# A change to a kernel

A Trainium2 kernel in raw Bass. Each change is traced through the code before it is run; then its result is given, and at the end why.

## The inputs

The reference program's inputs, by name, type and shape:

~~~text
L0_attn_x: float32 [2, 2048, 256]
L0_attn_norm_w: float32 [256]
L0_attn_in_proj_w: float32 [1024, 256]
L0_attn_conv_w: float32 [512, 4]
L0_attn_conv_b: float32 [512]
L0_attn_x_proj_w: float32 [48, 512]
L0_attn_dt_proj_w: float32 [512, 16]
L0_attn_dt_proj_b: float32 [512]
L0_attn_A_log: float32 [512, 16]
L0_attn_D: float32 [512]
L0_attn_out_proj_w: float32 [256, 512]
L0_ffn_w1_w: float32 [1024, 256]
L0_ffn_w1_s: float32 [1024]
L0_ffn_w2_w: float32 [1024, 256]
L0_ffn_w2_s: float32 [1024]
L0_ffn_h1_w: float32 [1024, 1024]
L0_ffn_h1_s: float32 [1024]
L0_ffn_h2_w: float32 [1024, 1024]
L0_ffn_h2_s: float32 [1024]
L0_ffn_w3_w: float32 [256, 1024]
L0_ffn_w3_s: float32 [256]
~~~

## The kernel

This version passes the check below. Parts that the changes do not touch are left out, as marked.

~~~python
from contextlib import ExitStack
import concourse.bass as bass
from concourse import mybir
ALU = mybir.AluOpType
ACT = mybir.ActivationFunctionType
AX = mybir.AxisListType
F32 = mybir.dt.float32
F32R = mybir.dt.float32r
I32 = mybir.dt.int32
P = 128
T = 256
TT = T // P
# ... lines 13 to 15 left out
class Steps:
    def __init__(self, sem, names):
        self.sem, self.names = sem, list(names)
        self.per_chunk = len(self.names)
    def at(self, chunk, name):
        return chunk * self.per_chunk + (2 * self.per_chunk + self.names.index(name) + 1)
    def piece(self, chunk, index):
        return chunk * (16 * self.per_chunk) + index * 16 + (2 * self.per_chunk + 1) * 16
def build(nc, x, in_proj, x_proj, dt_proj, out_proj, w1, w2, h1, h2, w3, cols, w3_s, out):
# ... lines 25 to 29 left out
    DT, KM, HM = DI // P, DM // P, HID // P
# ... lines 31 to 33 left out
    at, col_at = 0, {}
    for name, width in (("conv_w", DT * CONV), ("conv_b", DT), ("dt_b", DT), ("D", DT), ("A_log", DT * N),
                        ("norm_w", KM), ("w1_s", HM), ("w2_s", HM), ("h1_s", HM), ("h2_s", HM)):
# ... lines 37 to 42 left out
    with ctx:
# ... lines 44 to 47 left out
        def sem(name):
            return ctx.enter_context(nc.semaphore(name))
# ... lines 50 to 82 left out
        all_stats = sb("stats", [P, 3, TT, 6])
# ... lines 84 to 91 left out
        S = [sb(f"S{i}", [P, DT, T]) for i in range(3)]
# ... lines 93 to 97 left out
        first_decay = sb("first_decay", [P, N, DT])
        carried = sb("carried", [P, N, DT])
        zeros = sb("zeros", [P, DT])
        xt = sb("xt", [P, TT, DM])
        o = sb("o", [P, TT, DM])
        x1_both = sb("x1", [P, 2, TT, DM])
        x1 = [x1_both[:, i, :, :] for i in range(2)]
        xf_hi = sb("xf_hi", [P, KM, T], F32R)
        Rw = sb("Rw", [P, HM, T])
        Ghi = sb("Ghi", [P, HM, T], F32R)
        Glo = sb("Glo", [P, HM, T], F32R)
        xf_lo = sb("xf_lo", [P, KM, T], F32R)
        xfT_hi, xfT_lo = xf_hi[:, :, :], xf_lo[:, :, :]
        mr = [sb(f"mr{i}", [P, 2, TT]) for i in range(2)]
        tsm = sb("tsm", [P, 12, TT])
        fsm = sb("fsm", [P, 6, TT])
        SC = HID
        w_piece = sb("w_piece", [P, 2 * P])
        STAGES = [(w, src, k) for w, src, n in ((w_1, w1, KM), (w_2, w2, KM), (w_h1, h1, HM), (w_h2, h2, HM))
                  for k in range(n)] + [(w_3, w3, k) for k in range(0, HM, SC // DM)]
        inexact = sb("inexact", [1, 1])
        some_inexact = sb("some_inexact", [1, 1], I32)
        LAYER_PIECES = HM * HM // 2
        TAIL_PIECES = 2 * HM + LAYER_PIECES
        END_PIECES = LAYER_PIECES + TT * HM
        dA = [pb(f"dA{i}", [P, 2, T]) for i in range(2)]
        sT = [pb(f"sT{i}", [P, DI]) for i in range(TT)]
        hP = [pb(f"hP{i}", [P, 2, T]) for i in range(2)]
        fP = [pb(f"fP{i}", [P, 2, T]) for i in range(2)]
        def c_(name, i, n=1):
            return col[:, col_at[name] + i:col_at[name] + i + n]
        B_ORDER = [(i + HM // 4) % (HM // 2) for i in range(HM // 2)]
        ahead_vec = Steps(sem("ahead_vec"), ["x_stats", "x_aggr"])
        head_vec = Steps(sem("head_vec"),
                         ["z0", "z1", "tap0", "tap1", "tap2",
                          "sum", "res", "delta"])
        scan_vec = Steps(sem("scan_vec"),
                         [f"{k}{n}" for n in range(N) for k in ("d01_", "d23_")])
        acc_vec = Steps(sem("acc_vec"), [f"y{t}_{n}" for n in range(N) for t in range(TT)])
# ... lines 137 to 143 stand in the diff
        decay_act = Steps(sem("decay_act"), [f"{k}{n}" for n in range(N) for k in ("e01_", "e23_")])
        carry_act = Steps(sem("carry_act"), [f"h{n}" for n in range(N)])
        tail_act = Steps(sem("tail_act"),
# ... lines 147 to 154 stand in the diff
                        ["yT0", "yT1", "out", "xfT"] + [f"a{i}" for i in range(HM // 2)] + [f"b{i}" for i in B_ORDER]
                        + [f"h1_{m}" for m in range(HM)])
        end_pe = Steps(sem("end_pe"), [f"h2_{m}" for m in range(HM)] + ["w3"])
        head_pool = Steps(sem("head_pool"), ["first_rate", "X"])
        ROOT = ["minus", "w", "h", "g", "s", "sw", "n", "r", "nmr"]
        head_ln = Steps(sem("head_ln"), ["minus", "w1", "v", "w", "h", "g", "s", "sw", "n", "r", "nmr", "mr"])
        tail_ln = Steps(sem("tail_ln"), [f"{s}_{k}" for s in "ox" for k in ROOT])
        end_ln = Steps(sem("end_ln"), ROOT)
        carry_pool = Steps(sem("carry_pool"), ["low", "high"])
        scan_pool = Steps(sem("scan_pool"), [f"{k}{n}" for n in range(N) for k in ("product", "dBu")])
        tail_pool = Steps(sem("tail_pool"), ["x1", "lo0_1", "lo0_0"])
        end_pool = Steps(sem("end_pool"), ["lo1_0", "lo1_1", "lo2_0", "lo2_1", "out", "sum"])
        xh_in = Steps(sem("xh_in"), ["dma"] * 15 + ["landed"])
        xt_in = Steps(sem("xt_in"), ["dma"] * 15 + ["landed"])
        b_stored = Steps(sem("b_stored"), ["dma"] * 15 + ["landed"])
        b_in = [Steps(sem(f"b_in{i}"), range(LOADS // 2)) for i in range(2)]
        out_stored = Steps(sem("out_stored"), ["dma"] * 15 + ["landed"])
        tail_piece_in = Steps(sem("tail_piece_in"), range(TAIL_PIECES))
        tail_piece_used = Steps(sem("tail_piece_used"), range(TAIL_PIECES))
        end_piece_in = Steps(sem("end_piece_in"), range(END_PIECES))
        end_piece_used = Steps(sem("end_piece_used"), range(END_PIECES))
        M = range(HM)
        last_pe = Steps(sem("last_pe"),
                        ["yT0", "yT1", "out0", "out1"] + [f"e2_{m}" for m in M[:7]] + ["xfT", "e2_7", "e3"]
                        + [f"{k}{m}" for m in M for k in "ab"] + [f"f1_{m}" for m in M] + [f"f2_{m}" for m in M]
                        + ["f3_0", "f3_1"])
        last_act = Steps(sem("last_act"),
                         ["o_base", "e1_low", "e1_hi_low", "e1_mid", "e1_hi_mid"]
                         + [f"e1_{k}{m}" for m in (6, 7) for k in "gh"] + ["e2_g0", "e2_h0", "o_norm"]
                         + [f"e2_{k}{m}" for m in (1, 2, 3) for k in "gh"] + ["xf"]
                         + [f"e2_{k}{m}" for m in (4, 5, 6) for k in "gh"] + ["xf_hi", "e2_g7", "e2_h7", "ab_g0"]
                         + [s for m in M[1:] for s in (f"ab_g{m}", f"ab_h{m - 1}")] + ["ab_h7"]
                         + [f"f{i}_{k}{m}" for i in (1, 2) for m in M for k in "gh"])
        last_vec = Steps(sem("last_vec"),
                         ["y_d0", "y_d1", "yz0", "yz1", "e1_lo6", "e1_lo7", "o_add", "o_stats", "o_aggr", "e2_lo0",
                          "x1", "x_stats", "x_aggr"] + [f"e2_lo{m}" for m in range(1, 7)] + ["xf_lo", "e2_lo7", "ab_p0"]
                         + [s for m in M[1:] for s in (f"ab_p{m}", f"ab_lo{m - 1}")]
                         + ["ab_lo7", "e_scaled", "e_stats", "e_aggr", "f1_lo0", "f1_lo1", "e_norm", "e_sum"]
# ... lines 193 to 221 left out
        staging = [Rw[:, i * HM // 2:(i + 1) * HM // 2, :].rearrange("p a b -> p (a b)") for i in range(2)]
# ... lines 223 to 227 left out
        STAGE_BUF = [s % 7 if s < 20 else s - 20 for s in range(S_COUNT)]
        STAGE_USE = [STAGE_BUF[:s].count(STAGE_BUF[s]) for s in range(S_COUNT)]
        ON_POOL = (3, 4, 5, 6, 7)
        ROUND_AT = {0: (12,), 1: (13,), 2: (14,), 3: (15,), 4: (16,), 5: (17,), 6: (18,), 7: (19,), 10: (20,), 15: (21,)}
        MARK_AT = {0: (9,), 1: (10,), 2: (11,), 4: (12,), 5: (13,), 6: (14,), 7: (15,), 8: (16,), 9: (17,), 10: (18,),
                   11: (19,), 12: (20,), 18: (21,)}
        FIRST_BODY = 9
        counts = fP[0][0:1, :, :].rearrange("p a b -> p (a b)")
        def start(eng, *steps):
            for s in steps:
                eng.sem_inc(s.sem, 2 * s.per_chunk)
        def iterate(engine, body):
            body(0, 0, 0, scan=True, head=True)
            body(1, 1, 1, scan=True, head=True, tail=True)
            for c in range(2, CHUNKS - 1):
                body(c, c % 2, c % 3, scan=True, head=True, tail=True, end=True,
                     seq_start=(c % PER_SEQ == 0), head_seq_start=((c + 1) % PER_SEQ == 0))
            body(CHUNKS - 1, 1, (CHUNKS - 1) % 3, scan=True, tail=True, end=True)
        HALVES = 2 * N
        def rows_ahead(c, hs, late):
            return ([c + 1] if c < 2 and hs == 3 else []) + ([c + 2] if 1 <= c < CHUNKS - 2 and hs == late else [])
        def stages_at(c, hs, table):
            return table.get(hs, ()) if isinstance(c, int) and c == 0 else ()
        def slot(third, n):
            return (n + third) % 3
        def slot_before(c, n):
            return (c, n - 3) if n >= 3 else (c - 1, n - 3 + N)
        USES = (["yT0", "yT1", "out"] + [f"h2_{m}" for m in range(2, HM)] + ["xfT", "w3"] + [f"a{i}" for i in range(HM // 2)]
                + [f"b{i}" for i in B_ORDER] + [f"h1_{m}" for m in range(HM)])
        def ring(par, use):
            return fP[(par + USES.index(use)) % 2]
        def last_reader(c, use, tail=True, end=True):
            def reader(c, name):
                if name[:2] == "yT":
                    return tail_vec, c - 1, f"yz{name[2]}"
                if name == "out":
                    return tail_vec, c - 1, "o_add"
                if name == "xfT":
                    return tail_vec, c - 1, "xf_lo"
# ... lines 267 to 273 stand in the diff
            assert len(USES) % 2 == 1
            at = USES.index(use) - 2
            while at >= 0:
                of_end = USES[at] == "w3" or USES[at].startswith("h2")
                if end if of_end else tail:
                    return reader(c, USES[at])
                at -= 2
            return reader(c - 1, USES[at + len(USES)])
        def bank_h2(gp, m):
            return hP[m] if m < 2 else ring(gp, f"h2_{m}")
        LAST = CHUNKS - 1
        def is_last(f):
            return isinstance(f, int) and f == LAST - 1
        LAST_USES = ([f"e2_{m}" for m in M[:7]] + ["xfT", "e2_7"] + [f"{k}{m}" for m in M for k in "ab"]
                     + [f"f1_{m}" for m in M] + [f"f2_{m}" for m in M])
        LAST_BANKS = ([sT[t][:, :].rearrange("p (a b) -> p a b", a=2) for t in range(TT)]
                      + [dA[i][:, :, :] for i in range(2)])
        def last_bank(use):
            return LAST_BANKS[LAST_USES.index(use) % 4]
        def last_free(use):
            i = LAST_USES.index(use) - 4
            if i < 0:
                return (last_vec, "o_add") if i >= -2 else (last_vec, "yz1")
            name = LAST_USES[i]
            if name == "xfT":
                return last_vec, "xf_lo"
            if name[0] == "b":
                return last_vec, f"ab_p{name[1]}"
            if name[0] == "a":
                return last_act, f"ab_g{name[1]}"
            return last_act, f"{name[:3]}h{name[3]}"
        def last_hi(second, k):
            return last_set[2 + k // DT][:, k % DT, :] if second else Ghi[:, k, :]
        def last_lo(second, k):
            return last_set[k // DT][:, k % DT, :] if second else Glo[:, k, :]
        e_out, f_out = e_sp[:, 0:2, :], e_sp[:, 2:4, :]
        block = ctx.enter_context(nc.Block())
        @block.sync
        def _(sp):
# ... lines 313 to 353 left out
            def body(c, par, third, scan=False, head=False, tail=False, end=False, prepare=False,
# ... lines 355 to 370 left out
                if tail:
                    with sp.If(some_lo[0] != 0):
                        if end:
                            for t in range(TT):
                                with sp.Fori(0, HM) as k:
                                    sp.wait_ge(end_piece_used.sem,
                                               end_piece_used.at(c - 2, 0) - 1 + LAYER_PIECES + t * HM + k)
                                    sp.dma_start(w_piece[:, :], w3.rearrange("(k p) n -> k p n", p=P)[k])\
# ... lines 379 to 395 left out
                if end:
                    sp.wait_ge(end_pool.sem, end_pool.at(c - 2, "sum"))
# ... lines 398 to 402 left out
            def stream_end(g):
# ... lines 404 to 408 left out
                for t in range(TT):
                    with sp.Fori(0, HM) as k:
                        sp.wait_ge(end_piece_used.sem, end_piece_used.at(g, 0) - 1 + LAYER_PIECES + t * HM + k)
                        sp.dma_start(w_piece[:, :], w3.rearrange("(k p) n -> k p n", p=P)[k])\
# ... lines 413 to 435 left out
        def _(pool):
            start(pool, last_pool, last_ln, head_ln, tail_ln, end_ln, head_pool, carry_pool, scan_pool, tail_pool, end_pool)
# ... lines 438 to 448 left out
            def root(steps, c, names, w, g, s, r):
# ... lines 450 to 453 left out
                pool.tensor_tensor(r, w, half, ALU.mult).then_inc(steps.sem, 1)
                pool.tensor_tensor(g, w, half, ALU.pow).then_inc(steps.sem, 1)
                pool.wait_ge(steps.sem, steps.at(c, g_))
                pool.tensor_tensor(s, g, g, ALU.mult).then_inc(steps.sem, 1)
                pool.wait_ge(steps.sem, steps.at(c, s_))
                pool.tensor_tensor(s, s, r, ALU.mult).then_inc(steps.sem, 1)
# ... lines 460 to 462 left out
                pool.tensor_tensor(r, s, g, ALU.mult).then_inc(steps.sem, 1)
                pool.wait_ge(steps.sem, steps.at(c, r_))
            def normal(steps, c, mark, mv, sm, row):
                w, g, s, m = (sm[:, i, :] for i in range(row + 2, row + 6))
                names = [mark + k for k in ROOT]
                pool.tensor_tensor(m, mv[:, :, 0], minus_one, ALU.mult).then_inc(steps.sem, 1)
                pool.tensor_tensor(w, mv[:, :, 1], ln_eps, ALU.add).then_inc(steps.sem, 1)
                root(steps, c, names[1:8], w, g, s, sm[:, row, :])
                pool.tensor_tensor(sm[:, row + 1, :], m, sm[:, row, :], ALU.mult).then_inc(steps.sem, 1)
            def front(c, par, third, n):
# ... lines 473 to 482 left out
                pool.tensor_tensor(s[:, :, :], X[par][:, :, :], row[:, None, :].broadcast_to([P, DT, T]),
                                   ALU.mult).then_inc(scan_pool.sem, 1)
                pool.wait_ge(scan_pool.sem, scan_pool.at(c, f"product{n}"))
                pool.tensor_tensor(s[:, :, 0], s[:, :, 0], carried[:, n, :], ALU.add).then_inc(scan_pool.sem, 1)
            def carry_in(c, half, first):
# ... lines 488 to 494 left out
                def decayed():
# ... lines 496 to 498 left out
                    pool.tensor_tensor(carried[:, rows, :], carry[:, rows, :], first_decay[:, rows, :],
                                       ALU.mult).then_inc(carry_pool.sem, 1)
# ... lines 501 to 511 left out
            def head_factors(h):
                    w, g, s, m = hsm[:, 4:6, :], hsm[:, 6:8, :], hsm[:, 8:10, :], hsm[:, 10, :]
                    rows = hsm[:, 0:4, :].rearrange("p (a b) t -> p a b t", b=2)
                    pool.tensor_tensor(m, hmv[:, :, 0], minus_one, ALU.mult).then_inc(head_ln.sem, 1)
                    pool.tensor_tensor(w[:, 0, :], hmv[:, :, 1], ln_eps, ALU.add).then_inc(head_ln.sem, 1)
                    pool.tensor_tensor(w[:, 1, :], hmv[:, :, 1], both_scale, ALU.mult).then_inc(head_ln.sem, 1)
# ... lines 518 to 520 left out
                    pool.tensor_tensor(rows[:, :, 1, :], m[:, None, :].broadcast_to([P, 2, TT]), rows[:, :, 0, :],
                                       ALU.mult).then_inc(head_ln.sem, 1)
            def head_step(h, hp, hs, first):
# ... lines 524 to 529 left out
                if hs == 28:
# ... lines 531 to 533 left out
                    pool.tensor_tensor(first_decay[:, :, :], A[:, :].rearrange("p (d n) -> p n d", n=N),
                                       delta[hp][:, None, :, 0].broadcast_to([P, N, DT]),
                                       ALU.mult).then_inc(head_pool.sem, 1)
                    pool.tensor_tensor(X[hp][:, :, :], delta[hp][:, :, :], uc[hp][:, :, :],
                                       ALU.mult).then_inc(head_pool.sem, 1)
                if hs == 29:
                    carry_in(h, 0, first)
            def low_part(act_steps, c, name, half):
                rows = slice(half * HM // 2, (half + 1) * HM // 2)
                pool.wait_ge(act_steps.sem, act_steps.at(c, name))
                return pool.tensor_tensor(Glo[:, rows, :], Rw[:, rows, :], Ghi[:, rows, :].bitcast(F32), ALU.subtract)
# ... lines 545 to 557 left out
            def end_step(g, gp, hs):
                if hs in (0, 1):
                    low_part(tail_act, g, f"hi1_{hs}", hs).then_inc(end_pool.sem, 1)
                if hs in (12, 13):
                    low_part(end_act, g, f"hi2_{hs - 12}", hs - 12).then_inc(end_pool.sem, 1)
                if hs == 16:
                    pool.wait_ge(end_act.sem, end_act.at(g, "w3"))
                    pool.wait_ge(late_in, 16 * LATE)
                    pool.tensor_tensor(o[:, :, :], o[:, :, :], s_3[:, None, :].broadcast_to([P, TT, DM]),
                                       ALU.mult).then_inc(end_pool.sem, 1)
                if hs == 18:
                    pool.wait_ge(end_vec.sem, end_vec.at(g, "aggr"))
                    normal(end_ln, g, "", fmv, fsm, 0)
                if hs == 23:
                    pool.wait_ge(end_act.sem, end_act.at(g, "norm"))
                    pool.tensor_tensor(x1[gp][:, :, :], x1[gp][:, :, :], o[:, :, :], ALU.add).then_inc(end_pool.sem, 1)
            def body(c, par, third, scan=False, head=False, tail=False, end=False, prepare=False,
                     seq_start=None, head_seq_start=None):
                for hs in range(HALVES):
# ... lines 577 to 583 left out
                    for h in rows_ahead(c, hs, 20):
# ... lines 585 to 610 left out
            for q in range(2):
                wait_first(first_vec, f"X{q}")
                d = slice(2 * q, 2 * q + 2)
                p_ = pool.tensor_tensor(S[0][:, d, :], X[0][:, d, :],
                                        Bs[:, 0, 0, :][:, None, :].broadcast_to([P, 2, T]), ALU.mult)
# ... lines 616 to 622 left out
            for name, rows, dst, free in (("low", slice(0, 4), last_set[0][:, :, :], (tail_vec, "yz1")),
# ... lines 624 to 627 left out
                pool.tensor_tensor(dst, Rw[:, rows, :], hi.bitcast(F32), ALU.subtract).then_inc(last_pool.sem, 1)
# ... lines 629 to 637 left out
        def _(pe):
            start(pe, first_pe, last_pe, head_pe, turn_pe, tail_pe, end_pe, tail_piece_used, end_piece_used)
# ... lines 640 to 686 left out
            def head_step(h, hp, hs):
                if hs == 8:
                    pe.wait_ge(head_act.sem, head_act.at(h, "hn"))
                    pe.wait_ge(head_vec.sem, head_vec.at(h - 1, "delta"))
                    if h >= 3:
                        pe.wait_ge(end_act.sem, end_act.at(h - 3, "h2_1"))
# ... lines 693 to 728 left out
            def keep_warm(f, fp, count):
                steps, chunk, name = last_reader(f + 1, "h1_0")
                pe.wait_ge(steps.sem, steps.at(chunk, name))
                for _ in range(count):
                    pe.matmul(ring(1 - fp, "h1_0")[:, 0, 0:P], ident[:, :], ident[:, :], start=True, stop=True)
            def branch(f, fp, which, i, stream):
# ... lines 735 to 739 left out
                for t in range(2):
                    m = 2 * i + t
                    mm = split_products(ring(1 - fp, name)[:, t, :], (w_1, w_2)[which], slice(m * P, (m + 1) * P),
# ... lines 743 to 745 left out
            def hidden1_first(f, fp):
# ... lines 747 to 749 left out
                for k in range(HM // 2, HM):
                    for half in (Ghi, Glo):
                        pe.matmul(ring(1 - fp, "h1_0")[:, 0, :], w_h1[:, k, 0:P], half[:, k, :],
                                  start=(k == HM // 2 and half is Ghi), stop=False)
            def hidden1_second(f, fp):
                pe.wait_ge(tail_pool.sem, tail_pool.at(f, "lo0_0"))
                for k in range(HM // 2):
                    for half in (Ghi, Glo):
                        mm = pe.matmul(ring(1 - fp, "h1_0")[:, 0, :], w_h1[:, k, 0:P], half[:, k, :],
                                       start=False, stop=(k == HM // 2 - 1 and half is Glo))
                mm.then_inc(tail_pe.sem, 1)
            def hidden1(f, fp, m, stream):
# ... lines 762 to 771 left out
                split_products(ring(1 - fp, f"h1_{m}")[:, 0, :], w_h1, slice(m * P, (m + 1) * P), Ghi, Glo,
                               [(k + HM // 2) % HM for k in range(HM)],
                               tail_piece_used, tail_piece_in, f, piece if stream else None, second).then_inc(tail_pe.sem, 1)
            def hidden2(g, gp, m, stream, tail):
                second = None
                if m == 0:
                    pe.wait_ge(end_pool.sem, end_pool.at(g, "lo1_0"))
                    second = end_pool.sem, end_pool.at(g, "lo1_1")
                if m < 2:
                    pe.wait_ge(head_vec.sem, head_vec.at(g + 2, "delta"))
                else:
                    steps, chunk, name = last_reader(g + 2, f"h2_{m}", tail=tail)
                    pe.wait_ge(steps.sem, steps.at(chunk, name))
                split_products(bank_h2(gp, m)[:, 0, :], w_h2, slice(m * P, (m + 1) * P), Ghi, Glo, range(HM),
                               end_piece_used, end_piece_in, g, m * (HM // 2) if stream else None, second)\
                    .then_inc(end_pe.sem, 1)
# ... lines 788 to 794 left out
            def hidden2_low(g, m):
                pe.wait_ge(end_pool.sem, end_pool.at(g, "lo1_0"))
                for k in range(HM // 2):
                    pe.matmul(hP[m][:, 0, :], w_h2[:, k, m * P:(m + 1) * P], Glo[:, k, :], start=False, stop=False)
            def hidden2_second(g, m):
                pe.wait_ge(end_pool.sem, end_pool.at(g, "lo1_1"))
# ... lines 801 to 804 left out
                mm.then_inc(end_pe.sem, 1)
            def last_product(g, gp, stream, tail):
                steps, chunk, name = last_reader(g + 2, "w3", tail=tail)
                pe.wait_ge(steps.sem, steps.at(chunk, name))
                bank = ring(gp, "w3")
                toks = [slice(t * P, (t + 1) * P) for t in range(TT)]
                if stream:
                    pe.wait_ge(end_pool.sem, end_pool.at(g, "lo2_1"))
# ... lines 813 to 820 left out
                    pe.nop().then_inc(end_pe.sem, 1)
                    return
                for t in range(TT):
                    for half in range(2):
                        pe.wait_ge(end_act.sem, end_act.at(g, f"hi2_{half}"))
                        for k in range(half * HM // 2, (half + 1) * HM // 2):
                            pe.matmul(bank[:, t, :], Ghi[:, k, toks[t]], w_3[:, k, :], start=(k == 0), stop=False)
                    for half in range(2):
                        pe.wait_ge(end_pool.sem, end_pool.at(g, f"lo2_{half}"))
# ... lines 830 to 832 left out
                mm.then_inc(end_pe.sem, 1)
            def tail_step(f, fp, hs):
                if hs == 2:
                    for i in range(2):
                        steps, chunk, name = last_reader(f + 1, f"yT{i}")
                        pe.wait_ge(steps.sem, steps.at(chunk, name))
                        for t in range(TT):
                            pe.wait_ge(acc_vec.sem, acc_vec.at(f, f"y{t}_{N - 1}"))
                            for d in range(2):
                                mm = pe.transpose(ring(1 - fp, f"yT{i}")[:, d, t * P:(t + 1) * P],
                                                  acc[:, t, (2 * i + d) * P:(2 * i + d + 1) * P], ident[:, :])
                        mm.then_inc(tail_pe.sem, 1)
                if hs == 3:
# ... lines 846 to 848 left out
                    for t in range(TT):
                        mm = products(ring(1 - fp, "out")[:, t, :], lambda k: z[fp][:, k, t * P:(t + 1) * P],
                                      lambda k: w_out[:, k, :], DT)
                    mm.then_inc(tail_pe.sem, 1)
                if hs == 12:
# ... lines 854 to 856 left out
                    for k in range(KM):
                        for t in range(TT):
                            mm = pe.transpose(ring(1 - fp, "xfT")[:, k, t * P:(t + 1) * P],
# ... lines 860 to 883 left out
            def end_step(g, gp, hs, tail):
                if hs == 4:
                    with pe.If(some_lo[0] != 0):
                        for m in range(2):
                            hidden2(g, gp, m, True, tail)
# ... lines 889 to 891 left out
                if 5 <= hs < 11:
                    with pe.If(some_lo[0] != 0):
                        hidden2(g, gp, hs - 3, True, tail)
                    with pe.Else():
                        hidden2(g, gp, hs - 3, False, tail)
                if hs == 15:
                    with pe.If(some_lo[0] != 0):
                        last_product(g, gp, True, tail)
                    with pe.Else():
                        last_product(g, gp, False, tail)
# ... lines 902 to 1095 left out
        def _(act):
            start(act, first_act, last_act, head_act, decay_act, carry_act, tail_act, end_act, b_stored, b_in[0], b_in[1])
# ... lines 1098 to 1101 left out
            act.activation(A[:, :], c_("A_log", 0, DT * N), ACT.Exp).then_inc(A_made, 1)
# ... lines 1103 to 1170 left out
            def head_step(h, hp, hs, first):
# ... lines 1172 to 1174 left out
                if hs == 9:
                    act.wait_ge(head_pe.sem, head_pe.at(h, "hT"))
                    for k in range(KM):
                        a = act.activation(hT[:, k, :], hP[0][:, k, :], ACT.Copy, scale=c_("norm_w", k))
# ... lines 1179 to 1185 left out
                if hs == 14:
                    act.wait_ge(head_act.sem, head_act.at(h, "u1"))
                    for d in range(DT):
                        u = hP[(d // 2 + 1) % 2][:, d % 2, :]
                        a = act.activation(u, u, ACT.Identity,
                                           scale=c_("conv_w", d * CONV + CONV - 1), bias=c_("conv_b", d))
# ... lines 1192 to 1226 left out
            def silus(h, hp, f, fp, head, tail):
                if tail:
                    act.wait_ge(tail_act.sem, tail_act.at(f, f"a{HM - 1}"))
                    for i in (1, 0):
                        half = slice(i * HM // 2, (i + 1) * HM // 2)
                        act.activation(Rw[:, half, :], Rw[:, half, :], ACT.Silu).then_inc(tail_act.sem, 1)
# ... lines 1233 to 1241 left out
            def tail_step(f, fp, hs):
                if hs == 2:
                    act.wait_ge(xt_in.sem, xt_in.at(f, "landed"))
                    act.wait_ge(end_pool.sem, end_pool.at(f - 2, "sum"))
# ... lines 1246 to 1252 left out
                if hs == 14:
                    act.wait_ge(tail_pe.sem, tail_pe.at(f, "xfT"))
                    act.copy(xfT_hi, ring(1 - fp, "xfT")[:, :, :]).then_inc(tail_act.sem, 1)
                if hs in (16, 17):
                    if hs == 16:
                        act.wait_ge(end_pool.sem, end_pool.at(f - 1, "lo2_1"))
                    for i in (2 * hs - 32, 2 * hs - 31):
                        act.wait_ge(tail_pe.sem, tail_pe.at(f, f"a{i}"))
                        for t in range(2):
                            m = 2 * i + t
                            act.activation(Rw[:, m, :], ring(1 - fp, f"a{i}")[:, t, :], ACT.Copy,
                                           scale=c_("w1_s", m)).then_inc(tail_act.sem, 1)
                if hs in (19, 22):
                    half = 1 if hs == 19 else 0
                    rows = slice(half * HM // 2, (half + 1) * HM // 2)
                    if hs == 19:
                        act.wait_ge(end_pe.sem, end_pe.at(f - 1, "w3"))
                    act.wait_ge(tail_vec.sem, tail_vec.at(f, f"b{(half + 1) * HM // 2 - 1}"))
                    act.copy(Ghi[:, rows, :], Rw[:, rows, :]).then_inc(tail_act.sem, 1)
                if 25 <= hs < (31 if is_last(f) else 32):
                    m = hs - 25
                    if m == 0:
                        act.wait_ge(tail_pool.sem, tail_pool.at(f, "lo0_0"))
                    scaled(f, tail_act, tail_pe, f"h1_{m}", m, ring(1 - fp, f"h1_{m}"), c_("h1_s", m))
                if hs == 31 and not is_last(f):
                    m = HM - 1
                    gelu(f, tail_act, f"h1_{HM // 2 - 1}", 0)
                    scaled(f, tail_act, tail_pe, f"h1_{m}", m, ring(1 - fp, f"h1_{m}"), c_("h1_s", m))
                    round_half(f, tail_act, "gelu1_0", 0)
                    gelu(f, tail_act, f"h1_{m}", 1)
                    act.preload_act_table_set(LN_EXP)
            def scaled(c, steps, products, name, m, bank, scale):
                act.wait_ge(products.sem, products.at(c, name))
                act.activation(Rw[:, m, :], bank[:, 0, :], ACT.Copy, scale=scale).then_inc(steps.sem, 1)
            def gelu(c, steps, done, half):
                rows = slice(half * HM // 2, (half + 1) * HM // 2)
                act.wait_ge(steps.sem, steps.at(c, done))
                act.activation(Rw[:, rows, :], Rw[:, rows, :], ACT.Gelu).then_inc(steps.sem, 1)
            def round_half(c, steps, done, half):
                rows = slice(half * HM // 2, (half + 1) * HM // 2)
                act.wait_ge(steps.sem, steps.at(c, done))
                act.copy(Ghi[:, rows, :], Rw[:, rows, :]).then_inc(steps.sem, 1)
            def end_step(g, gp, hs):
                if hs == 0:
# ... lines 1297 to 1312 stand in the diff
                    act.copy(o[:, :, :], ring(gp, "w3")[:, :, :]).then_inc(end_act.sem, 1)
                if hs == 19:
                    act.wait_ge(end_ln.sem, end_ln.at(g, "nmr"))
                    normed(o, o, fsm, 0).then_inc(end_act.sem, 1)
            def body(c, par, third, scan=False, head=False, tail=False, end=False, prepare=False,
                     seq_start=None, head_seq_start=None):
                for hs in range(HALVES):
                    n = hs // 2
                    if head and hs == 24:
                        head_step(c + 1, 1 - par, hs, prepare if head_seq_start is None else head_seq_start)
                    if scan and hs % 2 == 0 and n > 0:
                        keep(c, third, n - 1)
                    if tail and hs == 0:
                        keep(c - 1, (third + 2) % 3, N - 1)
                    if scan and n + 1 < N:
                        front(c, par, n + 1, hs % 2)
                    if head and hs >= HALVES - 2:
                        front(c + 1, 1 - par, 0, hs % 2)
                    if tail and hs == 19:
                        tail_step(c - 1, 1 - par, hs)
                    if end:
                        end_step(c - 2, par, hs)
                    if tail and hs not in (19, 22):
                        tail_step(c - 1, 1 - par, hs)
                    if head and hs != 24:
                        head_step(c + 1, 1 - par, hs, prepare if head_seq_start is None else head_seq_start)
                    if tail and hs == 22:
                        tail_step(c - 1, 1 - par, hs)
                    if scan and hs % 4 == 1 and hs < 24:
                        load_B(c, par, 2 + hs // 4)
                    if hs == 18:
                        silus(c + 1, 1 - par, c - 1, 1 - par, head, tail)
                    for s in stages_at(c, hs, ROUND_AT):
                        round_stage(s)
            def wait_first(steps, name):
                act.wait_ge(steps.sem, steps.at(0, name))
            act.wait_ge(ident_made, 3)
            act.copy(ones_r[:, :], ones[:, :]).then_inc(ones_rounded, 1)
# ... lines 1351 to 1357 left out
            for k in range(KM):
                a = act.activation(hT[:, k, :], hP[0][:, k, :], ACT.Copy, scale=c_("norm_w", k))
# ... lines 1360 to 1362 left out
            for q in range(2):
# ... lines 1364 to 1366 left out
                for i in range(2):
                    d = 2 * q + i
                    a = act.activation(hP[1 - q][:, i, :], hP[1 - q][:, i, :], ACT.Identity,
                                       scale=c_("conv_w", d * CONV + CONV - 1), bias=c_("conv_b", d))
# ... lines 1371 to 1384 left out
            for q in range(2):
                wait_first(first_pe, f"d{q}")
                for i in range(2):
                    d = 2 * q + i
                    act.activation(delta[0][:, d, :], hP[q][:, i, :], ACT.Relu, bias=c_("dt_b", d))
                    a = act.activation(hP[q][:, i, :], hP[q][:, i, :], ACT.Abs, bias=c_("dt_b", d))
# ... lines 1391 to 1412 left out
            def gelu_tile(done, layer, m, bank, scale, second):
                act.wait_ge(*done)
                act.activation(Rw[:, m, :], bank, ACT.Gelu, scale=scale).then_inc(last_act.sem, 1)
                act.activation(last_hi(second, m), bank, ACT.Gelu, scale=scale).then_inc(last_act.sem, 1)
            def e2(m):
# ... lines 1418 to 1421 left out
                gelu_tile((last_pe.sem, last_pe.at(0, f"e2_{m}")), "e2", m, last_bank(f"e2_{m}")[:, 0, :],
                          c_("h2_s", m), False)
            act.preload_act_table_set("gelu_and_others")
            act.wait_ge(xt_in.sem, xt_in.at(LAST, "landed"))
            act.wait_ge(end_pool.sem, end_pool.at(LAST - 2, "sum"))
            normed(o, xt, mr[1], 0).then_inc(last_act.sem, 1)
            act.wait_ge(scan_pool.sem, scan_pool.at(LAST - 1, f"dBu{N - 1}"))
            for name, a, b, dst in (("low", 0, 4, last_set[2][:, :, :]), ("mid", 4, 6, last_set[3][:, 0:2, :])):
                act.wait_ge(tail_act.sem, tail_act.at(LAST - 1, f"h1_{b - 1}"))
                act.activation(Rw[:, a:b, :], Rw[:, a:b, :], ACT.Gelu).then_inc(last_act.sem, 1)
                wait_last(last_act, f"e1_{name}")
                act.copy(dst, Rw[:, a:b, :]).then_inc(last_act.sem, 1)
            for m in (6, 7):
                gelu_tile((tail_pe.sem, tail_pe.at(LAST - 1, f"h1_{m}")), "e1", m, ring(1, f"h1_{m}")[:, 0, :],
                          c_("h1_s", m), True)
# ... lines 1437 to 1450 left out
            for m in range(HM + 1):
                if m < HM:
                    wait_last(last_pe, f"a{m}")
                    act.activation(Rw[:, m, :], last_bank(f"a{m}")[:, 0, :], ACT.Silu,
                                   scale=c_("w1_s", m)).then_inc(last_act.sem, 1)
                if m > 0:
                    wait_last(last_vec, f"ab_p{m - 1}")
                    act.copy(last_hi(True, m - 1), Rw[:, m - 1, :]).then_inc(last_act.sem, 1)
            act.preload_act_table_set("gelu_and_others")
            for i, scale in ((1, "h1_s"), (2, "h2_s")):
                wait_last(last_vec, "ab_lo7" if i == 1 else "f1_lo7")
                for m in range(HM):
                    gelu_tile((last_pe.sem, last_pe.at(0, f"f{i}_{m}")), f"f{i}", m,
                              last_bank(f"f{i}_{m}")[:, 0, :], c_(scale, m), i == 2)
        @block.vector
        def _(dve):
            start(dve, ahead_vec, first_vec, last_vec, head_vec, scan_vec, acc_vec, tail_vec, end_vec)
# ... lines 1468 to 1480 left out
            def stats(steps, c, names, src, stat, mv):
# ... lines 1482 to 1489 left out
            def back(c, third, n, half):
# ... lines 1491 to 1495 left out
                a = dve.tensor_tensor_scan(pair, dA[half][:, :, :].rearrange("p d t -> p (d t)"), pair, 0.0,
                                           ALU.mult, ALU.add)
                a.then_inc(scan_vec.sem, 1)
            def gather(c, par, n, t):
                dve.wait_ge(turn_pe.sem, turn_pe.at(c, f"t{t}_{n}"))
                y, w = acc[:, t, :], CT[par][:, t, n:n + 1]
                if n == 0:
                    dve.wait_ge(head_act.sem, head_act.at(c, "ct"))
                    dve.wait_ge(tail_pe.sem, tail_pe.at(c - 1, "yT1"))
                    a = dve.tensor_scalar(y, sT[t][:, :], w, None, ALU.mult)
                else:
                    dve.wait_ge(acc_vec.sem, acc_vec.at(c, f"y{t}_{n - 1}"))
                    a = dve.scalar_tensor_tensor(y, sT[t][:, :], w, y, ALU.mult, ALU.add)
                a.then_inc(acc_vec.sem, 1)
            def head_step(h, hp, hs):
                if hs in (12, 13):
# ... lines 1512 to 1517 left out
                    dve.tensor_scalar(z[hp][:, 2 * q:2 * q + 2, :], hP[(q + 1) % 2][:, :, :], 1.0, None,
                                      ALU.mult).then_inc(head_vec.sem, 1)
                if hs in (16, 17, 18):
# ... lines 1521 to 1525 left out
                    for d in range(DT):
                        u = hP[(d // 2 + 1) % 2][:, d % 2, :]
                        a = dve.scalar_tensor_tensor(u, u_ext[:, d, k:k + T], c_("conv_w", d * CONV + k), u,
                                                     ALU.mult, ALU.add)
# ... lines 1530 to 1543 left out
                if hs == 27:
                    dve.wait_ge(head_act.sem, head_act.at(h, "l"))
                    for q in range(2):
                        d = slice(2 * q, 2 * q + 2)
                        a = dve.tensor_tensor(delta[hp][:, d, :], hP[q][:, :, :], X[hp][:, d, :], ALU.subtract)
                    a.then_inc(head_vec.sem, 1)
            def split_input(f, fp):
                dve.wait_ge(tail_act.sem, tail_act.at(f, "xf_hi"))
                dve.tensor_tensor(xfT_lo, ring(1 - fp, "xfT")[:, :, :], xfT_hi.bitcast(F32),
                                  ALU.subtract).then_inc(tail_vec.sem, 1)
            def tail_step(f, fp, hs, head):
                if hs == 1:
                    for i in range(2):
                        dve.wait_ge(tail_pe.sem, tail_pe.at(f, f"yT{i}"))
                        for d in (2 * i, 2 * i + 1):
                            y = ring(1 - fp, f"yT{i}")[:, d % 2, :]
                            a = dve.scalar_tensor_tensor(y, uc[fp][:, d, :], c_("D", d), y, ALU.mult, ALU.add)
                        a.then_inc(tail_vec.sem, 1)
                    for i in range(2):
                        dve.wait_ge(tail_vec.sem, tail_vec.at(f, f"y_d{i}"))
                        dve.tensor_tensor(z[fp][:, 2 * i:2 * i + 2, :], ring(1 - fp, f"yT{i}")[:, :, :],
                                          z[fp][:, 2 * i:2 * i + 2, :], ALU.mult).then_inc(tail_vec.sem, 1)
                if hs == 4:
                    dve.wait_ge(tail_act.sem, tail_act.at(f, "o_base"))
                    dve.wait_ge(tail_pe.sem, tail_pe.at(f, "out"))
                    dve.tensor_tensor(o[:, :, :], ring(1 - fp, "out")[:, :, :], o[:, :, :],
                                      ALU.add).then_inc(tail_vec.sem, 1)
                    dve.wait_ge(tail_vec.sem, tail_vec.at(f, "o_add"))
                    stats(tail_vec, f, ("o_stats", "o_aggr"), o, tstat, tmv)
                if hs == 8:
                    dve.wait_ge(tail_pool.sem, tail_pool.at(f, "x1"))
                    stats(tail_vec, f, ("x_stats", "x_aggr"), x1[fp], tstat, tmv)
                if hs in (19, 20, 21):
                    for i in {19: B_ORDER[:2], 20: B_ORDER[2:3], 21: B_ORDER[3:]}[hs]:
                        dve.wait_ge(tail_act.sem, tail_act.at(f, f"silu{2 * i // (HM // 2)}"))
                        dve.wait_ge(tail_pe.sem, tail_pe.at(f, f"b{i}"))
                        for t in range(2):
                            m = 2 * i + t
# ... lines 1582 to 1587 stand in the diff
            def body(c, par, third, scan=False, head=False, tail=False, end=False, prepare=False,
                     seq_start=None, head_seq_start=None):
                for hs in range(HALVES):
                    n = hs // 2
                    if scan:
                        back(c, third, n, hs % 2)
                    if hs % 2 == 0:
                        if scan and n >= 2:
                            gather(c, par, n - 2, 1)
                        if tail and n == 0:
                            gather(c - 1, 1 - par, N - 2, 1)
                    else:
                        if scan and n >= 1:
                            gather(c, par, n - 1, 0)
# ... lines 1602 to 1608 stand in the diff
                        split_input(c - 1, 1 - par)
                    if end:
                        end_step(c - 2, par, hs)
                    if tail:
                        tail_step(c - 1, 1 - par, hs, head)
                    if head:
                        head_step(c + 1, 1 - par, hs)
                    for s in stages_at(c, hs, MARK_AT):
                        mark_stage(s)
                    if isinstance(c, int) and c == 0 and hs == HALVES - 1:
                        dve.wait_ge(stage_counted, len(STAGES))
                        dve.tensor_reduce(inexact[:, 0:1], counts, AX.X, ALU.add).then_inc(flag_set, 1)
                        dve.wait_ge(flag_set, 1)
                        dve.tensor_scalar(some_inexact[:, :], inexact[:, 0:1], 0.0, None,
                                          ALU.is_gt).then_inc(flag_set, 1)
            def wait_first(steps, name):
                dve.wait_ge(steps.sem, steps.at(0, name))
            dve.wait_ge(xh_in.sem, xh_in.at(0, "landed"))
            stats(first_vec, 0, ("x_stats", "x_aggr"), xh, hstat, hmv)
            for s in range(3):
                mark_stage(s)
            for q in range(2):
                for k in range(CONV - 1):
                    if k == 0:
                        wait_first(first_act, f"base{q}")
                    else:
                        wait_first(first_vec, f"tap{q}_{k - 1}")
                    for i in range(2):
                        d = 2 * q + i
                        u = hP[1 - q][:, i, :]
                        a = dve.scalar_tensor_tensor(u, u_ext[:, d, k:k + T], c_("conv_w", d * CONV + k), u,
                                                     ALU.mult, ALU.add)
                    a.then_inc(first_vec.sem, 1)
            for s in range(3, 7):
                mark_stage(s)
            for q in range(2):
                pair = slice(2 * q, 2 * q + 2)
                wait_first(first_act, f"e{q}")
# ... lines 1647 to 1651 left out
            for q in range(2):
# ... lines 1653 to 1657 left out
                dve.tensor_tensor(X[0][:, pair, :], delta[0][:, pair, :], uc[0][:, pair, :],
                                  ALU.mult).then_inc(first_vec.sem, 1)
# ... lines 1660 to 1667 left out
            def low_tile(layer, m, second):
                wait_last(last_act, f"{layer}_h{m}")
                dve.tensor_tensor(last_lo(second, m), Rw[:, m, :], last_hi(second, m).bitcast(F32),
                                  ALU.subtract).then_inc(last_vec.sem, 1)
            def scaled_out(dst, banks, name):
                for t in range(TT):
                    wait_last(last_pe, name[t])
                    a = dve.tensor_tensor(dst[:, t, :], banks[t], s_3[:, :], ALU.mult)
# ... lines 1676 to 1679 left out
            for i in range(2):
                wait_last(last_pe, f"yT{i}")
                for d in (2 * i, 2 * i + 1):
                    y = hP[i][:, d % 2, :]
                    a = dve.scalar_tensor_tensor(y, uc[1][:, d, :], c_("D", d), y, ALU.mult, ALU.add)
                a.then_inc(last_vec.sem, 1)
            for i in range(2):
                wait_last(last_vec, f"y_d{i}")
                dve.tensor_tensor(z[1][:, 2 * i:2 * i + 2, :], hP[i][:, :, :], z[1][:, 2 * i:2 * i + 2, :],
                                  ALU.mult).then_inc(last_vec.sem, 1)
# ... lines 1690 to 1697 left out
            stats(last_vec, 0, ("o_stats", "o_aggr"), o, tstat, tmv)
# ... lines 1699 to 1703 left out
            stats(last_vec, 0, ("x_stats", "x_aggr"), x1[1], tstat, tmv)
# ... lines 1705 to 1711 left out
            for m in range(HM + 1):
                if m < HM:
                    wait_last(last_act, f"ab_g{m}")
                    wait_last(last_pe, f"b{m}")
                    dve.scalar_tensor_tensor(Rw[:, m, :], last_bank(f"b{m}")[:, 0, :], c_("w2_s", m), Rw[:, m, :],
                                             ALU.mult, ALU.mult).then_inc(last_vec.sem, 1)
# ... lines 1718 to 1722 left out
            stats(last_vec, 0, ("e_stats", "e_aggr"), e_out, fstat, fmv)
# ... lines 1724 to 1726 left out
            for t in range(TT):
                a = dve.tensor_scalar(e_out[:, t, :], e_out[:, t, :], fsm[:, 0, t:t + 1], fsm[:, 1, t:t + 1],
                                      ALU.mult, ALU.add)
# ... lines 1730 to 1738 left out
            stats(last_vec, 0, ("f_stats", "f_aggr"), f_out, hstat, hmv)
            wait_last(last_ln, "f_nmr")
            for t in range(TT):
                dve.tensor_scalar(f_out[:, t, :], f_out[:, t, :], hsm[:, 0, t:t + 1], hsm[:, 1, t:t + 1],
                                  ALU.mult, ALU.add).then_inc(last_vec.sem, 1)
                wait_last(last_vec, f"f_norm{t}")
                dve.tensor_tensor(x1[1][:, t, :], x1[1][:, t, :], f_out[:, t, :], ALU.add).then_inc(last_vec.sem, 1)
def kernel(**inputs):
# ... lines 1747 to 1755 left out
    arrays = {
# ... lines 1757 to 1760 left out
        "h1": a[F + "h1_w"].T, "h2": a[F + "h2_w"].T, "w3": a[F + "w3_w"].T,
        "cols": _np.concatenate([tiles(a[k]) for k in (
            A + "conv_w", A + "conv_b", A + "dt_proj_b", A + "D", A + "A_log", A + "norm_w",
            F + "w1_s", F + "w2_s", F + "h1_s", F + "h2_s")], axis=1),
# ... lines 1765 to 1774 left out
~~~

## The check

Each version is built for the chip and then run in the instruction-level simulator with its race detector on. The run must end, and the outputs must be finite and agree with the reference within bounds. A version can fail by a data race, a semaphore race, a deadlock, NaN or inf, wrong values, a read of memory that it has not written, or a refusal by the build. The simulator fills memory that was never written with NaN and refuses most reads of bytes that still belong to an earlier tile.

## Change 1, to the kernel above

~~~diff
--- before.py
+++ after.py
@@ -137,7 +137,7 @@
         tail_vec = Steps(sem("tail_vec"),
                          ["y_d0", "y_d1", "yz0", "yz1", "o_add", "o_stats", "o_aggr", "x_stats", "x_aggr", "xf_lo"] + [f"b{m}" for i in B_ORDER for m in (2 * i, 2 * i + 1)])
         end_vec = Steps(sem("end_vec"),
-                        ["stats", "aggr"])
+                        ["h2_6", "h2_7", "stats", "aggr"])
         head_act = Steps(sem("head_act"),
                          ["hn", "hT", "halo", "u0", "u1", "cbase", "silu0", "silu1",
                           "zs", "dtx", "ct", "v0", "v1", "e", "l", "first_decay"])
@@ -147,8 +147,8 @@
                          ["o_base", "o_norm", "xf", "xf_hi"] + [f"a{m}" for m in range(HM)]
                          + ["silu1", "silu0", "hi0_1", "hi0_0"] + [f"h1_{m}" for m in range(HM - 1)]
                          + ["gelu1_0", f"h1_{HM - 1}", "hi1_0", "gelu1_1", "hi1_1"])
-        end_act = Steps(sem("end_act"), [f"h2_{m}" for m in range(HM - 1)]
-                        + ["gelu2_0", f"h2_{HM - 1}", "hi2_0", "gelu2_1", "hi2_1", "w3", "norm"])
+        end_act = Steps(sem("end_act"), [f"h2_{m}" for m in range(HM - 2)]
+                        + ["gelu2_0", "hi2_0", "gelu2_1", "hi2_1", "w3", "norm"])
         head_pe = Steps(sem("head_pe"), ["hT", "z0", "z1", "u0", "u1", "xp", "cT", "d0", "d1"])
         turn_pe = Steps(sem("turn_pe"), [f"t{t}_{n}" for n in range(N) for t in range(TT)])
         tail_pe = Steps(sem("tail_pe"),
@@ -267,7 +267,7 @@
                 if name == "w3":
                     return end_act, c - 2, "w3"
                 if name.startswith("h2"):
-                    return end_act, c - 2, name
+                    return end_vec if name in ("h2_6", "h2_7") else end_act, c - 2, name
                 if name.startswith("h1"):
                     return tail_act, c - 1, name
                 return (tail_act if name[0] == "a" else tail_vec), c - 1, f"{name[0]}{2 * int(name[1:]) + 1}"
@@ -1297,16 +1297,16 @@
                     round_half(g, tail_act, "gelu1_1", 1)
                 if hs == 12:
                     round_half(g, end_act, "gelu2_1", 1)
-                if 4 <= hs < 12:
+                if 4 <= hs < 10:
                     m = hs - 4
                     if m == 0:
                         act.wait_ge(end_pool.sem, end_pool.at(g, "lo1_1"))
-                    if m == HM - 1:
-                        gelu(g, end_act, f"h2_{HM // 2 - 1}", 0)
                     scaled(g, end_act, end_pe, f"h2_{m}", m, bank_h2(gp, m), c_("h2_s", m))
                 if hs == 11:
+                    gelu(g, end_act, f"h2_{HM // 2 - 1}", 0)
                     round_half(g, end_act, "gelu2_0", 0)
-                    gelu(g, end_act, f"h2_{HM - 1}", 1)
+                    act.wait_ge(end_vec.sem, end_vec.at(g, "h2_7"))
+                    gelu(g, end_act, f"h2_{HM - 3}", 1)
                     act.preload_act_table_set(LN_EXP)
                 if hs == 16:
                     act.wait_ge(end_pe.sem, end_pe.at(g, "w3"))
@@ -1582,6 +1582,13 @@
                             dve.scalar_tensor_tensor(Rw[:, m, :], ring(1 - fp, f"b{i}")[:, t, :], c_("w2_s", m),
                                                      Rw[:, m, :], ALU.mult, ALU.mult).then_inc(tail_vec.sem, 1)
             def end_step(g, gp, hs):
+                if hs in (11, 12):
+                    m = hs - 5
+                    if m == 6:
+                        dve.wait_ge(end_pool.sem, end_pool.at(g, "lo1_1"))
+                    dve.wait_ge(end_pe.sem, end_pe.at(g, f"h2_{m}"))
+                    dve.tensor_scalar(Rw[:, m, :], ring(gp, f"h2_{m}")[:, 0, :], c_("h2_s", m), None,
+                                      ALU.mult).then_inc(end_vec.sem, 1)
                 if hs == 18:
                     dve.wait_ge(end_pool.sem, end_pool.at(g, "out"))
                     stats(end_vec, g, ("stats", "aggr"), o, fstat, fmv)
@@ -1602,7 +1609,7 @@
                         if tail and n == 0:
                             gather(c - 1, 1 - par, N - 1, 0)
                             gather(c - 1, 1 - par, N - 1, 1)
-                    for h in rows_ahead(c, hs, 13):
+                    for h in rows_ahead(c, hs, 11):
                         dve.wait_ge(xh_in.sem, xh_in.at(h, "landed"))
                         stats(ahead_vec, h, ("x_stats", "x_aggr"), xh, hstat, hmv)
                     if tail and hs == 15:
~~~

### Trace

1. Hunks in order.
- `end_vec` gains "h2_6", "h2_7"; `per_chunk` goes from 2 to 4.
- `end_act` drops "h2_6" and "h2_7"; with HM = 8 (from `M[:7]`, `e2_7`) `per_chunk` goes from 14 to 12.
- `reader`: the last reader of banks "h2_6", "h2_7" becomes `end_vec`.
- ACT `end_step`: `scaled` runs for m = 0..5 only. Both gelus sit at hs 11, the second behind a wait on `end_vec` "h2_7" and `end_act` "h2_5".
- DVE `end_step`: at hs 11 and 12, a `tensor_scalar` reads `ring(gp, "h2_6"/"h2_7")` (an `fP` bank) and writes `Rw[:, 6]`, `Rw[:, 7]`.
- DVE `rows_ahead(c, hs, 13)` becomes 11: the `xh_in` wait and the `ahead_vec` stats move two half-steps earlier.

2. Counts on `end_act`. Increments in ACT program order: h2_0..h2_5 (hs 4..9), gelu2_0, hi2_0, gelu2_1 (hs 11), hi2_1 (hs 12), w3 (hs 16), norm (hs 19). That is 12, in the listed order. For g = 0 the start is 24, h2_3 = 28, h2_5 = 30, gelu2_1 = 33, norm = 36. For g = 1, h2_0 = 37. The wait `end_act.at(h - 3, "h2_1")` names a surviving step. The counts agree.

3. Counts on `end_vec`. `start` adds 8. For g = 0: h2_6 = 9, h2_7 = 10, stats = 11, aggr = 12; for g = 1, h2_6 = 13. The DVE issues them at hs 11, 12, 18, 18, one increment each for the new pair. Pool's `end_vec.at(g, "aggr")` goes through `at` and follows the new numbering. Only the DVE increments this semaphore.

4. Legality. The `tensor_scalar` has one PSUM tensor input, a pointer scalar `c_("h2_s", m)` in SBUF and an fp32 SBUF output. The Trainium skill, page "PSUM — Partial Sum Buffer", allows VectorE one tensor input from PSUM and does not count pointer scalars. Shapes are [128, 256] on both sides. `col` is loaded before the first chunk; the wait for it on the DVE is in lines left out, and the new read follows `end_pe` h2_6 of body 2.

5. Does the write of `Rw[:, 6:8]` overtake older accesses? The last reader of rows 4..7 is Pool's `low_part(tail_act, g, "hi1_1", 1)`, which increments `end_pool` "lo1_1" after waiting for ACT's hi1_1 copy, itself behind gelu1_1. The line `dve.wait_ge(end_pool.sem, end_pool.at(g, "lo1_1"))` at m = 6 precedes both writes on the DVE queue and closes this. The next access is gelu half 1: rows 4, 5 are covered by `end_act` h2_5, rows 6, 7 by `end_vec >= h2_7`, a count that needs both DVE increments. `ring` equals `bank_h2` for m ≥ 2.

6. PSUM banks. `USES` indices: yT0 0, yT1 1, out 2, h2_2..h2_7 3..8, xfT 9, w3 10, a0 11. With c = 2, gp = 0, `1 - fp` = 0:
- h2_6 (index 7) is `fP[1]`. PE waits for reader(h2_4), `end_act` g. ACT reads `fP[1]` at h2_4 and not again until xf_hi.
- h2_7 (index 8) is `fP[0]`. PE waits for reader(h2_5), `end_act` h2_5, complete before the matmul, hence before the DVE read.
- xfT (index 9, `fP[1]`): `last_reader(f + 1, "xfT")` gives `end_vec`, chunk c − 2, "h2_6" = 9. The call is in lines 854 to 856, left out.
- w3 (index 10, `fP[0]`): `last_product` waits `end_vec` "h2_7" = 10.
Each tile [128, 2, 256] fp32 is one 2 KiB bank. While the DVE reads `fP[1]` for h2_6, PE writes `fP[0]`; while the DVE reads `fP[0]`, PE may write xfT to `fP[1]`. No bank is shared at once.

In body 1 (end false) xfT still names h2_6, of chunk −1: count 5, which `start`'s 8 already meets. In the last body `tail` and `end` are both true. The parity of `at` keeps "h2_6"/"h2_7" out of the fallback `reader(c - 1, ...)`, which reaches indices 21..26.

7. Is there a cycle through ACT's hs 11 wait on the DVE's hs 12? ACT order at hs 11 of body c: `front(c, par, 6, 1)`, then `end_step`, which blocks on `end_vec` h2_7. The DVE must get through hs 12 up to `end_step`:
- hs 11: `back(n = 5, half 1)`, `gather(c, par, 4, 0)`, the moved stats, h2_6, tail and head steps.
- hs 12: `back(n = 6, half 0)`, `gather(c, par, 4, 1)`, h2_7.
`back(6, 0)` needs decay e01_6, which ACT issues at hs 10 (`front(c, par, n + 1, 0)` with n = 5), and Pool's dBu6. The decays issued by ACT after the block (e01_7 at hs 12) are needed by the DVE only at hs 14.

Pool's front for n = 6 reuses slot S of n = 3 (`slot_before`), freed by ACT's `keep(c, third, 3)` at hs 8 and by PE's turn for n = 3. The B rows for n = 6 come from `load_B`, whose last calls before the block are at hs 1, 5, 9; the mapping of n to load index is left out. Pool's own `end_step` wait for hi2_0 sits at hs 12, hi2_1 at hs 13; Pool's position of dBu6 is in lines 577 to 583, left out. The passing code has the DVE's hs 12 `back` fed in lockstep numbering, and Pool blocks on hi2_1 only at hs 13, after its hs 12 work. hi2_0 is issued before the new ACT wait. The gathers need turn t1_4, which depends on scan n = 4 and gather t1_3. PE issues h2_7 at hs 10, waiting for ACT h2_5 (hs 9). The printed lines form no cycle.

DVE `head_step` at hs 12 comes after `end_step` in the body, so its waits do not stand before h2_7. DVE `tail_step` has nothing at hs 9..12.

8. The moved stats. They read `xh` after `xh_in` "landed" for h = c + 2 and write `hstat`, `hmv`. The landing depends on SP, whose load waits on ACT's "hn" for h = c + 1; PE consumes "hn" at hs 8, so ACT issues it before hs 11. SP's place for this load is left out; SP's printed waits (`end_pool` "sum" of c − 2, streamed pieces) matter only if they precede the load, and then the old hs 13 would have blocked before the hs 18 stats that "sum" needs. So the load precedes them. The earlier reader of `hmv` is Pool's `head_factors(c + 1)` at hs 20 of body c − 1 (hs 3 for c = 1). ACT's "hn" follows those factors, the load follows "hn", and the DVE wait follows the load, which orders the overwrite regardless of half-step. For c = 1, hs 3 yields h = 2 and hs 11 yields h = 3, in the same increment order.

9. Removed block. ACT no longer waits on `end_pe` h2_6, h2_7. Do ACT's writes of `Ghi` (hi2_0 rows 0..3) overtake PE's reads of `Ghi` in h2_6 and h2_7? In the passing code `round_half(g, end_act, "gelu2_0", 0)` came after `scaled` h2_7, which waited `end_pe` h2_7. Now at hs 11 ACT has waited only `end_pe` h2_5 (hs 9), then `end_act` h2_3 and gelu2_0, and `act.copy(Ghi[:, 0:4, :], Rw[:, 0:4, :])` follows. The wait on `end_vec` h2_7 stands one line later. `hidden2` for m = 6 and 7 reads `Ghi`, `Glo` over `range(HM)`. Another path: ACT's fronts at hs 10, 11 wait on DVE scans of n = 5; `back(5, 1)` precedes the DVE's h2_6 wait. `keep(c, third, 4)` at hs 10 waits on scan n = 4. None implies PE's h2_7 at hs 10 completed; ACT `head_step` at hs 9 waits on `head_pe` "hT" from PE hs 8, and a wait at hs 10 is left out. The write of `Ghi[:, 0:4]` is unordered against the h2_7 matmuls, first in body 2, g = 0.

10. Weighing. Counts, banks, `Rw` and the moved stats close; no printed cycle appears. The lost `end_pe` h2_7 wait leaves ACT's hi2_0 copy racing PE's reads of `Ghi`. The forecast is a data race.

Verdict before the run: it fails with a data race (chance of passing: 10 in 100).

### Result

The version failed with a data race.

~~~text
RaceCondition: Single-core race (core 0)
WRITE(Ghi) without proper synchronization with prior op READ(Ghi) which is PE instruction #801, but this WRITE is only synchronized with PE instructions through #780.
Prior Instruction I-7449 :  PE Matmult wait:S[end_act]>=30 out=[dt.float32@fP0_set:[[512, 128], [1, 256]]] in=[dt.float32r@Ghi_set:[[2048, 128], [1, 256]], dt.float32r@w_h2_set+896:[[8192, 128], [1, 128]]] start_tensor_calc=True stop_tensor_calc=False tile_size=(128, 128) tile_position=(0, 0) 
Current Instruction I-27222 : ACT TensorCopy wait:S[end_act]>=31 out=[dt.float32r@Ghi_set:[[2048, 128], [1, 1024]]] in=[dt.float32@Rw_set:[[2048, 128], [1, 1024]]]  update:S[end_act]++1
~~~

## Trying a fix

Step 9 found this fault: PE instruction #801 is an h2_7 product (`w_h2_set+896`, `fP0_set`, its wait `end_act>=30`), and the ACT copy waiting for `end_act>=31` is hi2_0, ordered with PE only through #780. The repair must restore the `end_pe` h2_7 wait before that copy.

~~~diff
--- before.py
+++ after.py
@@ -1305,4 +1305,5 @@
                 if hs == 11:
                     gelu(g, end_act, f"h2_{HM // 2 - 1}", 0)
+                    act.wait_ge(end_pe.sem, end_pe.at(g, f"h2_{HM - 1}"))
                     round_half(g, end_act, "gelu2_0", 0)
                     act.wait_ge(end_vec.sem, end_vec.at(g, "h2_7"))
~~~

The added wait counts all eight `hidden2` products, so their reads of `Ghi` and `Glo` precede hi2_0, and Pool's following write of `Glo` is ordered too. No count changes, and the passing code already waited for the same PE step before this copy, so the line brings no new kind of cycle. The remaining risk is a second fault behind the first: the DVE's hs 12 step now feeding ACT, or the moved stats, whose partners are partly left out. Chance of passing: 82 in 100.

The patched version passed the check.

The run confirms that ordering the hi2_0 copy behind the whole of h2_7 cures the race with the counts unchanged; the patched version was not run on a chip. No other part of the change is undone. The copy can no longer overlap the h2_7 matmuls, as it could not before the change. Moving the `end_vec` "h2_7" wait above the copy would order it too, but would also hold hi2_0 behind the DVE's hs 12 step.

## Why change 1 failed

The deciding rule comes from the Trainium skill, "Trainium Architecture — The Big Picture": engines are ordered only by semaphores. Before the change, the `end_pe` wait inside `scaled` for m = 7 protected the copy. A chip would therefore be exposed too (not run), because h2_7 could multiply rows that already hold the next layer's values.

The trace in hindsight. Step 9 decided it by listing the waits lost with `scaled` for m = 6, 7.

Step 6 is false in "reaches indices 21..26": the loop leaves `at` at −1 or −2 and `USES` has 27 entries, so the fallback reaches 26 or 25. Its conclusion stands.

Steps 4, 6, 7, 8 and 9 rested partly on left-out lines: the `col` wait, the xfT wait, Pool's dBu6, SP's load after "hn", and ACT's `front` waits. The patched version passes, so the check finds no fault behind those doubts. The trace named no second fault, and none showed.

To carry over. When a PSUM evacuation moves to another engine, list the waits on PE that leave the old engine's queue with it. Then check each later write, on that queue or ordered through it, to a buffer those matmuls read, as `Ghi` here: some wait before the write, direct or through another engine, must still order it after them.
